# A change to a kernel

A Trainium2 kernel in raw Bass. Each change is traced through the code before it is run; then its result is given, and at the end why.

## The inputs

The reference program's inputs, by name, type and shape:

~~~text
x: float32 [6250, 256]
src: int32 [200000]
dst: int32 [200000]
edge_weight: float32 [200000]
L0_gnn_W: float32 [256, 256]
L0_mix_Wq: float32 [256, 256]
L0_mix_Wkv: float32 [512, 256]
L0_mix_Wproj: float32 [256, 256]
L0_mix_bproj: float32 [256]
L0_ffn_W_fx: float32 [256, 512]
L0_ffn_b_fx: float32 [512]
L0_ffn_W_x: float32 [256, 512]
L0_ffn_b_x: float32 [512]
L0_ffn_W_slice: float32 [64, 64]
L0_ffn_b_slice: float32 [64]
L0_ffn_W_q: float32 [64, 64]
L0_ffn_W_k: float32 [64, 64]
L0_ffn_W_v: float32 [64, 64]
L0_ffn_W_out: float32 [512, 256]
L0_ffn_b_out: float32 [256]
L0_ffn_temperature: float32 [1, 8, 1, 1]
L1_gnn_c1_w1: float32 [256, 256]
L1_gnn_c1_b1: float32 [256]
L1_gnn_c1_w2: float32 [256, 256]
L1_gnn_c1_b2: float32 [256]
L1_gnn_c1_g: float32 [256]
L1_gnn_c1_b: float32 [256]
L1_gnn_bn1_g: float32 [256]
L1_gnn_bn1_b: float32 [256]
L1_gnn_c2_w1: float32 [256, 256]
L1_gnn_c2_b1: float32 [256]
L1_gnn_c2_w2: float32 [256, 256]
L1_gnn_c2_b2: float32 [256]
L1_gnn_c2_g: float32 [256]
L1_gnn_c2_b: float32 [256]
L1_gnn_bn2_g: float32 [256]
L1_gnn_bn2_b: float32 [256]
L1_mix_wq: float32 [256, 256]
L1_mix_wk: float32 [256, 256]
L1_mix_wv: float32 [256, 256]
L1_mix_wo: float32 [256, 256]
L1_mix_bo: float32 [256]
L1_mix_ln_k_g: float32 [64]
L1_mix_ln_k_b: float32 [64]
L1_mix_ln_v_g: float32 [64]
L1_mix_ln_v_b: float32 [64]
L1_ffn_gamma: float32 [256]
L1_ffn_beta: float32 [256]
L1_ffn_Wr: float32 [256, 8]
L1_ffn_br: float32 [8]
L1_ffn_W1: float32 [8, 256, 512]
L1_ffn_b1: float32 [8, 512]
L1_ffn_W2: float32 [8, 512, 256]
L1_ffn_b2: float32 [8, 256]
~~~

## The kernel

This version passes the check below. Parts that the changes do not touch are left out, as marked.

~~~python
import concourse.bass as bass
from concourse import mybir
from contextlib import ExitStack, contextmanager
F32 = mybir.dt.float32
I32 = mybir.dt.int32
I16 = mybir.dt.int16
BF16 = mybir.dt.bfloat16
ALU = mybir.AluOpType
ACT = mybir.ActivationFunctionType
AX = mybir.AxisListType
P = 128
NODES = 6250
EDGES = 200000
C = 256
KC = C // P
TILES = -(-NODES // P)
LAST = NODES - (TILES - 1) * P
PADDED = TILES * P
# ... lines 19 to 30 left out
class Core:
    pass
def start_at_two(engine, *sems):
    for s in sems:
        engine.sem_inc(s, 2)
def ready(engine, sem, t):
    engine.wait_ge(sem, t + 3)
def free(engine, sem, t):
# ... lines 39 to 52 stand in the diff
        head(2 * i + 1, 1, i)
        tail(2 * i, 0, False)
        head(2 * i + 2, 0, i + 1)
        tail(2 * i + 1, 1, False)
    head(count - 1, 1, count // 2 - 1)
    tail(count - 2, 0, False)
    tail(count - 1, 1, True)
def interleaved(engine, count, head_a, head_b, tail_a, tail_b):
    def step(t, u):
        head_a(t + 1, 1 - u)
        tail_a(t, u)
        head_b(t + 1, 1 - u)
        tail_b(t, u)
    head_a(0, 0)
    head_b(0, 0)
    with engine.Fori(0, count // 2 - 1) as i:
# ... lines 69 to 75 left out
def no_head(t, u, i):
    pass
def no_tail(t, u, rows):
# ... lines 79 to 104 left out
def setup_stage(nc, k):
    with stage(nc) as (sb, pb, sem):
# ... lines 107 to 120 left out
        turned = pb("turned")
        deg_ps = pb("deg_ps")
        s_load, s_x, s_zero, s_const, s_iota = (sem(n) for n in ("dst_loaded", "x_loaded", "zeroed", "const_ready", "iota_ready"))
        s_f, s_part, s_lh, s_ends, s_turned, s_red, s_int, s_win = (sem(n) for n in (
            "dst_float", "parts_int", "parts_ready", "ends_ready", "ends_turned", "ends_reduced", "bounds_ready", "bounds_moved"))
        s_hot, s_free, s_deg, s_degs, s_r, s_half = (sem(n) for n in ("hot_ready", "hot_free", "deg_ready", "deg_copied", "root_ready", "half_ready"))
        with nc.Block() as block:
# ... lines 128 to 153 left out
            def _(dve):
# ... lines 155 to 166 left out
                ends_ps = turned[0:GROUPS // 2, :].rearrange("i (e j p) -> i e j p", e=2, j=2)
# ... lines 168 to 174 left out
                with dve.Fori(0, TRIPS) as i:
# ... lines 176 to 189 left out
            def _(pe):
# ... lines 191 to 193 left out
                for e in range(2):
                    for j in range(2):
                        last = nc.tensor.transpose(turned[0:GROUPS // 2, P * (2 * e + j):P * (2 * e + j + 1)],
# ... lines 197 to 199 left out
                with pe.Fori(0, TRIPS) as i:
# ... lines 201 to 208 left out
def edge_stage(nc, k, name, weighted, turn):
    gathered = turn * 256 * TRIPS
    with stage(nc) as (sb, pb, sem):
        edge = [sb(f"{name}_edge{b}", [P, 3, 16], I32) for b in range(2)]
        dest = [sb(f"{name}_dest{b}", [P, 16]) for b in range(2)]
        rows = sb(f"{name}_rows", [P, 2, SUB, C])
# ... lines 215 to 219 left out
        with nc.Block() as block:
            @block.sync
            def _(sp):
                with sp.Fori(0, TRIPS) as i:
# ... lines 224 to 229 left out
            def _(pool):
                with pool.Fori(0, TRIPS) as i:
# ... lines 232 to 242 left out
            def _(dve):
# ... lines 244 to 263 left out
                with dve.Fori(0, TRIPS) as i:
                    for b in range(2):
                        dve.wait_ge(s_edge[b], 16 * i + 16)
                        nc.vector.tensor_copy(dest[b][:, :], edge[b][:, 1, :]).then_inc(s_dest, 1)
                        for j in range(2):
                            first = dve.value_load(k.windows[0:1, bass.ds(8 * i + 4 * b + 2 * j, 1)], min_val=0, max_val=PADDED - 1)
                            end = dve.value_load(k.windows[0:1, bass.ds(8 * i + 4 * b + 2 * j + 1, 1)], min_val=1, max_val=PADDED)
# ... lines 271 to 277 left out
                            with dve.If(end > first + WINDOW):
                                with dve.Fori(first + WINDOW, end, WINDOW) as w:
# ... lines 280 to 286 left out
            def _(pe):
# ... lines 288 to 297 left out
                with pe.Fori(0, TRIPS) as i:
                    for b in range(2):
                        for j in range(2):
                            first = pe.value_load(k.windows[0:1, bass.ds(8 * i + 4 * b + 2 * j, 1)], min_val=0, max_val=PADDED - 1)
                            end = pe.value_load(k.windows[0:1, bass.ds(8 * i + 4 * b + 2 * j + 1, 1)], min_val=1, max_val=PADDED)
# ... lines 303 to 307 left out
                            with pe.If(end > first + WINDOW):
                                with pe.Fori(first + WINDOW, end, WINDOW) as w:
# ... lines 310 to 315 left out
def residents(nc, k, ctx):
# ... lines 317 to 341 left out
    k.s_stored = [ctx.enter_context(nc.semaphore(f"expert_rows_stored{u}")) for u in range(2)]
# ... lines 343 to 347 left out
    k.rows = wide[:, n:n + TILES * C].rearrange("p (t c) -> p t c", c=C)
# ... lines 349 to 355 left out
    def step(instruction):
        instruction.then_inc(s_step, 1)
        done[0] += 1
        dve.wait_ge(s_step, done[0])
# ... lines 360 to 372 left out
def first_stats_stage(nc, k):
    with stage(nc) as (sb, pb, sem):
        s_stats, s_step, s_rstd = (sem(f"in_{n}") for n in ("stats", "moment_steps", "rstd"))
        with nc.Block() as block:
            @block.vector
            def _(dve):
                with dve.Fori(0, TILES) as t:
# ... lines 380 to 387 left out
def keys_stage(nc, k):
    with stage(nc) as (sb, pb, sem):
# ... lines 390 to 392 left out
        xt = [sb(f"ky_xt{u}", [P, KC, P]) for u in range(2)]
# ... lines 394 to 400 left out
        turned = [pb(f"ky_turned{u}") for u in range(2)]
# ... lines 402 to 405 left out
        s_stored = [sem(f"ky_table_stored{u}") for u in range(2)]
        s_w, s_done, s_ctx, s_m = (sem(f"ky_{n}") for n in ("weights_loaded", "context_ready", "context_masked", "mix_ready"))
        s_xn, s_kept, s_turned, s_xt, s_row, s_kv, s_neg, s_exp, s_val, s_key, s_sum = (sem(f"ky_{n}") for n in (
            "rows_ready", "rows_kept", "rows_turned", "turned_copied", "table_row", "kv_ready", "negative_ready",
            "exp_ready", "value_copied", "key_ready", "context_added"))
        with nc.Block() as block:
            @block.sync
            def _(sp):
# ... lines 414 to 416 left out
                for u in range(2):
                    sp.sem_inc(s_stored[u], 16)
                def head(t, u, i):
                    ready(sp, s_row, t)
                    sp.dma_start(table_rows(k, t), row[u][:, :]).then_inc(s_stored[u], 16)
                pipelined(sp, head, no_tail)
                sp.wait_ge(s_stored[0], 16 + 16 * (TILES // 2 + 1))
                sp.wait_ge(s_stored[1], 16 + 16 * (TILES // 2))
            @block.gpsimd
            def _(pool):
                start_at_two(pool, s_kept)
                def head(t, u, i):
                    ready(pool, s_xn, t)
                    nc.gpsimd.tensor_copy(at(k.rows, t), xn[u][:, :]).then_inc(s_kept, 1)
                pipelined(pool, head, no_tail)
            @block.vector
            def _(dve):
                start_at_two(dve, s_xn, s_neg, s_key)
                def head(t, u, i):
                    free(dve, s_turned, t)
# ... lines 437 to 451 stand in the diff
                    nc.vector.tensor_tensor(ctx_t[:, a, :], context[:, a * P:(a + 1) * P], blocks[:, :], ALU.mult).then_inc(s_ctx, 1)
                nc.vector.tensor_copy(k.key_sum[:, :], keysum[:, 0:C])
                dve.wait_ge(s_m, 1)
                nc.vector.tensor_copy(k.mix0[:, :, :].rearrange("p k n -> p (k n)"), proj[:, :])
            @block.scalar
# ... lines 457 to 468 stand in the diff
                    nc.scalar.activation(val[u][:, :], kv[u][:, C:2 * C], ACT.Copy).then_inc(s_val, 1)
                    free(act, s_key, t)
                    nc.scalar.activation(exp[u][:, :], neg[u][:, :], ACT.Exp).then_inc(s_exp, 1)
                pipelined(act, head, tail)
            @block.tensor
            def _(pe):
                start_at_two(pe, s_turned, s_kv, s_sum)
                for bank in (context, keysum):
                    nc.tensor.matmul(bank[:, 0:C], k.zero_b[:, :], k.zero_wide[:, 0:C], start=True, stop=False, skip_group_check=True)
                pe.wait_ge(s_w, 48)
                def head(t, u, i):
                    ready(pe, s_xn, t)
                    free(pe, s_xt, t)
                    for a in range(KC):
                        last = nc.tensor.transpose(turned[u][:, a * P:(a + 1) * P], xn[u][:, a * P:(a + 1) * P], k.ident[:, :])
                    last.then_inc(s_turned, 1)
                    ready(pe, s_xt, t)
                    free(pe, s_key, t)
                    free(pe, s_val, t)
                    for a in range(KC):
                        last = nc.tensor.matmul(kv[u][:, :], xt[u][:, a, :], w[:, a, :], start=(a == 0), stop=(a == KC - 1))
                    last.then_inc(s_kv, 1)
                def tail(t, u, rows):
                    ready(pe, s_key, t)
                    ready(pe, s_val, t)
                    stop = rows == LAST
# ... lines 495 to 507 left out
def first_update_stage(nc, k):
    with stage(nc) as (sb, pb, sem):
# ... lines 510 to 523 left out
        turned = [pb(f"fu_turned{u}") for u in range(2)]
# ... lines 525 to 528 left out
        s_turned, s_rows_t, s_agg, s_q, s_neg, s_exp, s_phi, s_prod, s_sum, s_max, s_den, s_qn, s_qt, s_qnt, s_out, s_add, s_x, s_stats = (
            sem(f"fu_{n}") for n in ("rows_turned", "turned_copied", "sums_copied", "query_ready", "negative_ready", "exp_ready", "phi_ready",
                                     "product_ready", "denominator_summed", "denominator_guarded", "denominator_inverted", "query_scaled",
                                     "query_turned", "query_copied", "out_ready", "out_added", "x_updated", "stats_ready"))
        s_step, s_rstd, s_rows, s_att = (sem(f"fu_{n}") for n in ("moment_steps", "rstd", "rows_copied", "attention_biased"))
        with nc.Block() as block:
# ... lines 535 to 540 left out
            def _(pool):
                start_at_two(pool, s_rows)
                def head(t, u, i):
                    free(pool, s_turned, t)
                    nc.gpsimd.tensor_copy(rows_in[u][:, :], at(k.rows, t)).then_inc(s_rows, 1)
                pipelined(pool, head, no_tail)
                row_scale(nc, pool, k, s_step, s_rstd)
            @block.vector
            def _(dve):
                start_at_two(dve, s_neg, s_phi, s_prod, s_sum, s_max, s_den, s_qn, s_att, s_add, s_x, s_stats)
                dve.wait_ge(s_w, 48)
                def head(t, u, i):
# ... lines 553 to 558 stand in the diff
                    ready(dve, s_phi, t)
                    nc.vector.tensor_tensor(prod[u][:, :], phi[u][:, :], k.key_sum[:, :], ALU.mult).then_inc(s_prod, 1)
                    ready(dve, s_prod, t)
                    nc.vector.tensor_reduce(den[u][:, 0, :], prod[u][:, :].rearrange("p (h d) -> p h d", h=HEADS0), AX.X, ALU.add).then_inc(s_sum, 1)
                    ready(dve, s_sum, t)
                    nc.vector.tensor_scalar(den[u][:, 1, :], den[u][:, 0, :], 1e-6, None, ALU.max).then_inc(s_max, 1)
                    ready(dve, s_max, t)
                    nc.vector.reciprocal(den[u][:, 2, :], den[u][:, 1, :]).then_inc(s_den, 1)
                    ready(dve, s_den, t)
                    free(dve, s_qt, t)
# ... lines 569 to 575 stand in the diff
                    nc.vector.scalar_tensor_tensor(at(k.x, t), out[u][:, C:2 * C], col(k.norm, t), at(k.x, t), ALU.mult, ALU.add).then_inc(s_add, 1)
                    ready(dve, s_att, t)
                    ready(dve, s_add, t)
                    nc.vector.tensor_tensor(at(k.x, t), at(k.x, t), attended[u][:, :], ALU.add).then_inc(s_x, 1)
# ... lines 580 to 586 stand in the diff
            def _(act):
                start_at_two(act, s_agg, s_rows_t, s_exp, s_qnt)
                def head(t, u, i):
                    ready(act, s_turned, t)
                    free(act, s_q, t)
                    nc.scalar.activation(rows_t[u][:, :, :].rearrange("p k n -> p (k n)"), turned[u][:, 0:C], ACT.Copy).then_inc(s_rows_t, 1)
                    free(act, s_out, t)
                    nc.scalar.activation(agg_t[u][:, :, :], nodes(k, t), ACT.Copy).then_inc(s_agg, 1)
                    ready(act, s_neg, t)
                    nc.scalar.activation(exp[u][:, :], neg[u][:, :], ACT.Exp).then_inc(s_exp, 1)
                def tail(t, u, rows):
                    ready(act, s_qt, t)
                    free(act, s_out, t)
                    nc.scalar.activation(qn_t[u][:, :, :].rearrange("p k n -> p (k n)"), q_turned[u][:, 0:C], ACT.Copy).then_inc(s_qnt, 1)
                pipelined(act, head, tail)
            @block.tensor
            def _(pe):
                start_at_two(pe, s_turned, s_q, s_qt, s_out)
                pe.wait_ge(s_w, 48)
                def head(t, u, i):
                    ready(pe, s_rows, t)
                    free(pe, s_rows_t, t)
                    for a in range(KC):
                        last = nc.tensor.transpose(turned[u][:, a * P:(a + 1) * P], rows_in[u][:, a * P:(a + 1) * P], k.ident[:, :])
# ... lines 611 to 682 left out
def slices_stage(nc, k, token, logits):
    with stage(nc) as (sb, pb, sem):
        xn = [sb(f"sw_xn{u}", [P, C + 1]) for u in range(2)]
        xt = [sb(f"sw_xt{u}", [P, KC, P]) for u in range(2)]
# ... lines 687 to 691 left out
        turned = [pb(f"sw_turned{u}") for u in range(2)]
        s_one, s_xn, s_turned, s_xt, s_lg, s_biased, s_top, s_off, s_exp, s_sum, s_inv, s_soft, s_kept, s_tok = (sem(f"sw_{n}") for n in (
# ... lines 694 to 697 left out
        with nc.Block() as block:
# ... lines 699 to 701 left out
                def head(t, u, i):
                    pass
                def tail(t, u, rows):
                    ready(pool, s_soft, t)
                    nc.gpsimd.tensor_copy(at(k.soft, t), soft[u][:, :]).then_inc(s_kept, 1)
                pipelined(pool, head, tail)
            @block.vector
            def _(dve):
                start_at_two(dve, s_xn, s_biased, s_top, s_off, s_sum, s_inv, s_soft)
                for u in range(2):
                    nc.vector.memset(xn[u][:, C:C + 1], 1.0).then_inc(s_one, 1)
# ... lines 713 to 719 stand in the diff
                    ready(dve, s_biased, t)
                    nc.vector.tensor_reduce(top[u][:, :], by_head(logit[u][:, :]), AX.X, ALU.max).then_inc(s_top, 1)
# ... lines 722 to 727 stand in the diff
                    nc.vector.reciprocal(den[u][:, 1, :], den[u][:, 0, :]).then_inc(s_inv, 1)
                    ready(dve, s_inv, t)
# ... lines 730 to 736 stand in the diff
                def head(t, u, i):
                    ready(act, s_turned, t)
                    free(act, s_lg, t)
                    nc.scalar.activation(xt[u][:, :, :].rearrange("p k n -> p (k n)"), turned[u][:, 0:C], ACT.Copy).then_inc(s_xt, 1)
                def tail(t, u, rows):
                    ready(act, s_off, t)
                    free(act, s_soft, t)
                    nc.scalar.activation(exp[u][:, :], logit[u][:, :], ACT.Exp).then_inc(s_exp, 1)
                pipelined(act, head, tail)
            @block.tensor
            def _(pe):
# ... lines 748 to 750 left out
                def head(t, u, i):
                    ready(pe, s_xn, t)
                    free(pe, s_xt, t)
                    for a in range(KC):
                        last = nc.tensor.transpose(turned[u][:, a * P:(a + 1) * P], xn[u][:, a * P:(a + 1) * P], k.ident[:, :])
                    last.then_inc(s_turned, 1)
                    ready(pe, s_xt, t)
                    free(pe, s_biased, t)
                    for a in range(KC):
                        last = nc.tensor.matmul(logits[u][:, :], xt[u][:, a, :], k.w_slice[:, a, :], start=(a == 0), stop=(a == KC - 1))
                    last.then_inc(s_lg, 1)
                def tail(t, u, rows):
                    ready(pe, s_soft, t)
                    pe.wait_ge(s_one, 2)
                    for q in range(4):
                        last = nc.tensor.matmul(token[q][:, 0:C + 1], soft[u][0:rows, q * P:(q + 1) * P], xn[u][0:rows, :], start=False,
                                                stop=(rows == LAST), skip_group_check=True)
                    last.then_inc(s_tok, 1)
# ... lines 769 to 818 left out
                    def step(instruction):
                        instruction.then_inc(s_v, 1)
                        done[0] += 1
                        dve.wait_ge(s_v, done[0])
# ... lines 823 to 888 left out
def second_update_stage(nc, k):
    with stage(nc) as (sb, pb, sem):
# ... lines 891 to 893 left out
        turned = [pb(f"su_turned{u}") for u in range(2)]
        out = [pb(f"su_out{u}") for u in range(2)]
        s_w, s_zeros = sem("su_bias_loaded"), sem("su_zeros_stored")
        s_soft, s_turned, s_copied, s_out, s_add, s_x, s_stats, s_step, s_rstd = (sem(f"su_{n}") for n in (
            "softmax_copied", "softmax_turned", "turned_copied", "out_ready", "out_added", "x_updated", "stats_ready", "moment_steps", "rstd"))
        with nc.Block() as block:
# ... lines 900 to 906 left out
            def _(pool):
                start_at_two(pool, s_soft)
                def head(t, u, i):
                    free(pool, s_turned, t)
                    nc.gpsimd.tensor_copy(soft[u][:, :], at(k.soft, t)).then_inc(s_soft, 1)
                pipelined(pool, head, no_tail)
                row_scale(nc, pool, k, s_step, s_rstd)
            @block.vector
            def _(dve):
                start_at_two(dve, s_add, s_x, s_stats)
                dve.wait_ge(s_w, 16)
                def tail(t, u, rows):
                    ready(dve, s_out, t)
                    nc.vector.tensor_tensor(at(k.x, t), at(k.x, t), out[u][:, 0:C], ALU.add).then_inc(s_add, 1)
                    ready(dve, s_add, t)
                    nc.vector.tensor_tensor(at(k.x, t), at(k.x, t), bias[:, :], ALU.add).then_inc(s_x, 1)
                    ready(dve, s_x, t)
                    carry(dve, k)
                    row_stats(nc, k, t).then_inc(s_stats, 1)
                pipelined(dve, no_head, tail)
# ... lines 927 to 929 left out
            def _(act):
                start_at_two(act, s_copied)
                def head(t, u, i):
                    ready(act, s_turned, t)
                    free(act, s_out, t)
                    nc.scalar.activation(soft_t[u][:, :, :].rearrange("p k n -> p (k n)"), turned[u][:, :], ACT.Copy).then_inc(s_copied, 1)
                pipelined(act, head, no_tail)
            @block.tensor
            def _(pe):
                start_at_two(pe, s_turned, s_out)
                def head(t, u, i):
                    ready(pe, s_soft, t)
                    free(pe, s_copied, t)
                    for a in range(4):
                        last = nc.tensor.transpose(turned[u][:, a * P:(a + 1) * P], soft[u][:, a * P:(a + 1) * P], k.ident[:, :])
                    last.then_inc(s_turned, 1)
                def tail(t, u, rows):
                    ready(pe, s_copied, t)
                    free(pe, s_add, t)
                    for q in range(4):
                        last = nc.tensor.matmul(out[u][:, 0:C], soft_t[u][:, q, :], k.slices[:, q, :], start=(q == 0), stop=(q == 3))
                    last.then_inc(s_out, 1)
# ... lines 952 to 959 left out
def layer1_stage(nc, k, hk, product, keysum):
    with stage(nc) as (sb, pb, sem):
# ... lines 962 to 964 left out
        xt = [sb(f"la_xt{u}", [P, KC, P]) for u in range(2)]
# ... lines 966 to 971 left out
        turned = [pb(f"la_turned{u}") for u in range(2)]
        vp = [pb(f"la_v{u}") for u in range(2)]
        s_stored = [sem(f"la_table_stored{u}") for u in range(2)]
        s_w = sem("la_weights_loaded")
        s_xn, s_kept, s_turned, s_xt, s_h, s_pre, s_row, s_bn, s_mv, s_eps, s_rs, s_mid, s_kv, s_sum = (sem(f"la_{n}") for n in (
# ... lines 977 to 980 left out
        with nc.Block() as block:
            @block.sync
            def _(sp):
# ... lines 984 to 986 left out
                for u in range(2):
                    sp.sem_inc(s_stored[u], 16)
                def tail(t, u, rows):
                    ready(sp, s_row, t)
                    sp.dma_start(table_rows(k, t), row[u][:, :]).then_inc(s_stored[u], 16)
                pipelined(sp, no_head, tail)
                sp.wait_ge(s_stored[0], 16 + 16 * (TILES // 2 + 1))
                sp.wait_ge(s_stored[1], 16 + 16 * (TILES // 2))
# ... lines 995 to 997 left out
                def head(t, u, i):
                    ready(pool, s_xn, t)
                    nc.gpsimd.tensor_copy(at(k.rows, t), xn[u][:, :]).then_inc(s_kept, 1)
                def tail(t, u, rows):
                    ready(pool, s_mv, t)
                    carry(pool, k)
                    nc.gpsimd.tensor_scalar(rs[u][:, :], mv[u][:, :, 1], EPS, None, ALU.add).then_inc(s_eps, 1)
                    ready(pool, s_eps, t)
                    nc.gpsimd.tensor_tensor(rs[u][:, :], rs[u][:, :], k.half[:, 0:1].to_broadcast([P, 8]), ALU.pow).then_inc(s_rs, 1)
                pipelined(pool, head, tail)
            @block.vector
            def _(dve):
                start_at_two(dve, s_xn, s_pre, s_bn, s_mv, s_mid, s_kv)
                dve.wait_ge(s_w, 48)
                def head(t, u, i):
# ... lines 1013 to 1019 stand in the diff
                    for h in range(8):
                        src = hk[u][:, C + HD1 * h:C + HD1 * (h + 1)] if h < 4 else vp[u][:, HD1 * (h - 4):HD1 * (h - 3)]
                        last = nc.vector.bn_stats(bn[u][:, h, :], src)
                    last.then_inc(s_bn, 1)
                    ready(dve, s_bn, t)
                    free(dve, s_kv, t)
                    carry(dve, k)
                    for h in range(8):
                        last = nc.vector.bn_aggr(mv[u][:, h, :], bn[u][:, h, :])
                    last.then_inc(s_mv, 1)
                    ready(dve, s_mv, t)
# ... lines 1031 to 1041 stand in the diff
                def head(t, u, i):
# ... lines 1043 to 1051 stand in the diff
            def _(pe):
                start_at_two(pe, s_turned, s_h, s_sum)
                for bank in (product, keysum):
                    nc.tensor.matmul(bank[:, 0:C + KC], k.zero_b[:, :], k.zero_wide[:, 0:C + KC], start=True, stop=False, skip_group_check=True)
                pe.wait_ge(s_w, 48)
                def head(t, u, i):
                    ready(pe, s_xn, t)
                    free(pe, s_xt, t)
                    for a in range(KC):
                        last = nc.tensor.transpose(turned[u][:, a * P:(a + 1) * P], xn[u][:, a * P:(a + 1) * P], k.ident[:, :])
                    last.then_inc(s_turned, 1)
                    ready(pe, s_xt, t)
                    free(pe, s_mid, t)
                    for a in range(KC):
                        nc.tensor.matmul(hk[u][:, :], xt[u][:, a, :], w[:, a, 0:2 * C], start=(a == 0), stop=(a == KC - 1))
                    for a in range(KC):
                        last = nc.tensor.matmul(vp[u][:, 0:C], xt[u][:, a, :], w[:, a, 2 * C:3 * C], start=(a == 0), stop=(a == KC - 1))
                    last.then_inc(s_h, 1)
                def tail(t, u, rows):
                    ready(pe, s_kv, t)
                    stop = rows == LAST
# ... lines 1073 to 1112 left out
                    def step(instruction):
                        instruction.then_inc(s_v, 1)
                        done[0] += 1
                        dve.wait_ge(s_v, done[0])
# ... lines 1117 to 1168 left out
def convolve_stage(nc, k, name, w2_in, b2_in, gamma1, beta1, gamma2, beta2, scale, shift):
# ... lines 1170 to 1173 left out
    with stage(nc) as (sb, pb, sem):
# ... lines 1175 to 1182 left out
        with nc.Block() as block:
# ... lines 1184 to 1188 left out
            def _(dve):
                def tail(c, u, last_chunk):
                    ready(dve, s_h, c)
                    chunk_stats = stats[:, :, c:c + 1, :] if isinstance(c, int) else stats[:, :, bass.ds(c, 1), :]
                    carry(dve, k)
                    for a in range(KC):
                        last = nc.vector.bn_stats(chunk_stats[:, a, 0, :], chunk(c)[:, a, 0:SHORT if last_chunk else CHUNK])
                    last.then_inc(s_stats, 1)
                pipelined_chunks(dve, CHUNKS, no_head, tail)
            @block.scalar
            def _(act):
                start_at_two(act, s_h)
                act.wait_ge(s_w, 32)
                def tail(c, u, last_chunk):
                    ready(act, s_out, c)
                    for a in range(KC):
                        last = nc.scalar.activation(chunk(c)[:, a, :], out[u][a][:, 0:CHUNK], ACT.Identity, bias=b2[:, a:a + 1])
                    last.then_inc(s_h, 1)
                pipelined_chunks(act, CHUNKS, no_head, tail)
            @block.tensor
            def _(pe):
                start_at_two(pe, s_out)
                pe.wait_ge(s_w, 32)
                def head(c, u, i):
                    free(pe, s_h, c)
                    for a in range(KC):
                        for b in range(KC):
                            last = nc.tensor.matmul(out[u][a][:, 0:CHUNK], w2[:, b, a * P:(a + 1) * P], chunk(c)[:, b, :], start=(b == 0), stop=(b == KC - 1))
                    last.then_inc(s_out, 1)
                pipelined_chunks(pe, CHUNKS, head, no_tail)
# ... lines 1219 to 1235 left out
def table2_stage(nc, k, scale, shift):
    with stage(nc) as (sb, pb, sem):
# ... lines 1238 to 1243 left out
        s_stored = [sem(f"tb_table_stored{u}") for u in range(2)]
        s_w, s_h, s_out, s_pre, s_row = (sem(f"tb_{n}") for n in ("weights_loaded", "h_ready", "out_ready", "bias_added", "table_row"))
        with nc.Block() as block:
            @block.sync
            def _(sp):
                sp.dma_start(w1[:, :, :], k.ins["L1_gnn_c2_w1"].rearrange("(k p) n -> p k n", p=P)).then_inc(s_w, 16)
                sp.dma_start(b1[:, :], k.ins["L1_gnn_c2_b1"].partition_broadcast(P)).then_inc(s_w, 16)
                for u in range(2):
                    sp.sem_inc(s_stored[u], 16)
                def tail(t, u, rows):
                    ready(sp, s_row, t)
                    sp.dma_start(table_rows(k, t), row[u][:, :]).then_inc(s_stored[u], 16)
                pipelined(sp, no_head, tail)
                sp.wait_ge(s_stored[0], 16 + 16 * (TILES // 2 + 1))
                sp.wait_ge(s_stored[1], 16 + 16 * (TILES // 2))
            @block.vector
            def _(dve):
                start_at_two(dve, s_pre)
                dve.wait_ge(s_w, 32)
                def tail(t, u, rows):
                    ready(dve, s_out, t)
                    free(dve, s_row, t)
                    nc.vector.tensor_tensor(pre[u][:, :], out[u][:, 0:C], b1[:, :], ALU.add).then_inc(s_pre, 1)
                pipelined(dve, no_head, tail)
            @block.scalar
            def _(act):
                start_at_two(act, s_h, s_row)
                def head(t, u, i):
                    free(act, s_out, t)
# ... lines 1273 to 1283 stand in the diff
                pe.wait_ge(s_w, 32)
                def head(t, u, i):
                    ready(pe, s_h, t)
                    free(pe, s_pre, t)
                    for a in range(KC):
                        last = nc.tensor.matmul(out[u][:, 0:C], h_t[u][:, a, :], w1[:, a, :], start=(a == 0), stop=(a == KC - 1))
                    last.then_inc(s_out, 1)
                pipelined(pe, head, no_tail)
def third_update_stage(nc, k, scale, shift):
    with stage(nc) as (sb, pb, sem):
# ... lines 1294 to 1296 left out
        xt = [sb(f"tu_xt{u}", [P, KC, P]) for u in range(2)]
        res = [sb(f"tu_res{u}", [P, C]) for u in range(2)]
        turned = [pb(f"tu_turned{u}") for u in range(2)]
# ... lines 1300 to 1302 left out
        s_h, s_xn, s_turned, s_xt, s_out, s_res, s_relu, s_add, s_x, s_stats, s_step, s_rstd = (sem(f"tu_{n}") for n in (
            "h_ready", "rows_copied", "turned", "rows_turned_copied", "out_ready", "residual_added", "relu_added", "out_added", "x_updated",
            "stats_ready", "moment_steps", "rstd"))
        with nc.Block() as block:
# ... lines 1307 to 1310 left out
            def _(pool):
                start_at_two(pool, s_xn)
                def head(t, u, i):
                    free(pool, s_turned, t)
                    free(pool, s_res, t)
                    nc.gpsimd.tensor_copy(xn[u][:, :], at(k.rows, t)).then_inc(s_xn, 1)
                pipelined(pool, head, no_tail)
                row_scale(nc, pool, k, s_step, s_rstd)
            @block.vector
            def _(dve):
                start_at_two(dve, s_res, s_relu, s_add, s_x, s_stats)
                dve.wait_ge(s_w, 16)
                def head(t, u, i):
                    ready(dve, s_turned, t)
                    ready(dve, s_xn, t)
                    free(dve, s_relu, t)
                    nc.vector.tensor_tensor(res[u][:, :], turned[u][:, 0:C], xn[u][:, :], ALU.add).then_inc(s_res, 1)
                def tail(t, u, rows):
                    ready(dve, s_res, t)
                    nc.vector.scalar_tensor_tensor(at(k.x, t), res[u][:, :], 0.0, at(k.x, t), ALU.max, ALU.add).then_inc(s_relu, 1)
                    ready(dve, s_relu, t)
                    ready(dve, s_out, t)
                    nc.vector.tensor_tensor(at(k.x, t), at(k.x, t), out[u][:, 0:C], ALU.add).then_inc(s_add, 1)
                    ready(dve, s_add, t)
                    nc.vector.tensor_tensor(at(k.x, t), at(k.x, t), bias[:, :], ALU.add).then_inc(s_x, 1)
# ... lines 1336 to 1342 stand in the diff
            def _(act):
                start_at_two(act, s_h, s_xt)
                def head(t, u, i):
                    free(act, s_turned, t)
                    for a in range(KC):
                        last = nc.scalar.activation(h_t[u][:, a, :], nodes(k, t)[:, a, :], ACT.Identity, bias=shift[:, a:a + 1], scale=scale[:, a:a + 1])
                    last.then_inc(s_h, 1)
                    ready(act, s_turned, t)
                    free(act, s_out, t)
                    nc.scalar.activation(xt[u][:, :, :].rearrange("p k n -> p (k n)"), x_turned[u][:, 0:C], ACT.Copy).then_inc(s_xt, 1)
                pipelined(act, head, no_tail)
            @block.tensor
            def _(pe):
                start_at_two(pe, s_turned, s_out)
                def head(t, u, i):
                    ready(pe, s_h, t)
                    ready(pe, s_xn, t)
                    free(pe, s_xt, t)
                    free(pe, s_res, t)
                    for a in range(KC):
                        nc.tensor.transpose(turned[u][:, a * P:(a + 1) * P], h_t[u][:, a, :], k.ident[:, :])
# ... lines 1364 to 1366 left out
                def tail(t, u, rows):
                    ready(pe, s_xt, t)
                    free(pe, s_add, t)
                    for a in range(KC):
                        last = nc.tensor.matmul(out[u][:, 0:C], xt[u][:, a, :], k.mix1[:, a, :], start=(a == 0), stop=(a == KC - 1))
                    last.then_inc(s_out, 1)
                pipelined(pe, head, tail)
def router_stage(nc, k):
    E = EXPERTS
    with stage(nc) as (sb, pb, sem):
# ... lines 1377 to 1382 left out
        xt = [sb(f"ro_xt{u}", [P, KC, P]) for u in range(2)]
        logit = sb("ro_logit", [P, TILES, E])
        turned = [pb(f"ro_turned{u}") for u in range(2)]
        logits = [pb(f"ro_logits{u}") for u in range(2)]
        s_w = sem("ro_weights_loaded")
        s_z, s_zg, s_xn, s_turned, s_xt, s_kept, s_lg, s_logit = (sem(f"ro_{n}") for n in (
            "z_ready", "scaled", "rows_ready", "rows_turned", "turned_copied", "turned_kept", "logits_ready", "bias_added"))
        with nc.Block() as block:
# ... lines 1391 to 1397 left out
            def _(pool):
                start_at_two(pool, s_kept)
                def head(t, u, i):
                    ready(pool, s_xn, t)
                    nc.gpsimd.tensor_copy(at(k.rows, t), xn[u][:, :]).then_inc(s_kept, 1)
                pipelined(pool, head, no_tail)
            @block.vector
            def _(dve):
# ... lines 1406 to 1409 left out
                    normalise(nc, k, z[u][:, :], t).then_inc(s_z, 1)
                    ready(dve, s_z, t)
                    free(dve, s_xn, t)
                    nc.vector.tensor_tensor(zg[u][:, :], z[u][:, :], gb[:, 0, :], ALU.mult).then_inc(s_zg, 1)
                    ready(dve, s_zg, t)
                    free(dve, s_turned, t)
                    free(dve, s_kept, t)
                    nc.vector.tensor_tensor(xn[u][:, :], zg[u][:, :], gb[:, 1, :], ALU.add).then_inc(s_xn, 1)
# ... lines 1418 to 1424 stand in the diff
                def head(t, u, i):
                    ready(act, s_turned, t)
                    free(act, s_lg, t)
                    nc.scalar.activation(xt[u][:, :, :].rearrange("p k n -> p (k n)"), turned[u][:, 0:C], ACT.Copy).then_inc(s_xt, 1)
                pipelined(act, head, no_tail)
            @block.tensor
            def _(pe):
                start_at_two(pe, s_turned, s_lg)
                pe.wait_ge(s_w, 64)
                def head(t, u, i):
                    ready(pe, s_xn, t)
                    free(pe, s_xt, t)
                    for a in range(KC):
                        last = nc.tensor.transpose(turned[u][:, a * P:(a + 1) * P], xn[u][:, a * P:(a + 1) * P], k.ident[:, :])
                    last.then_inc(s_turned, 1)
                def tail(t, u, rows):
                    ready(pe, s_xt, t)
                    free(pe, s_logit, t)
                    for a in range(KC):
                        last = nc.tensor.matmul(logits[u][:, 0:E], xt[u][:, a, :], wr[:, a, :], start=(a == 0), stop=(a == KC - 1))
                    last.then_inc(s_lg, 1)
# ... lines 1446 to 1456 left out
        before = sb("pl_before", [P, P])
# ... lines 1458 to 1469 left out
                def step(instruction):
                    instruction.then_inc(s_v, 1)
                    done[0] += 1
                    dve.wait_ge(s_v, done[0])
# ... lines 1474 to 1559 left out
def scatter_stage(nc, k, w1, w2, b1, s_w):
    with stage(nc) as (sb, pb, sem):
# ... lines 1562 to 1564 left out
        with nc.Block() as block:
# ... lines 1566 to 1572 left out
            def _(dve):
                start_at_two(dve, s_slot)
                def head(t, u, i):
                    free(dve, s_done, t)
                    nc.vector.tensor_copy(slot[u][:, :], at(k.slot, t)).then_inc(s_slot, 1)
                pipelined(dve, head, no_tail)
            @block.scalar
            def _(act):
                start_at_two(act, s_row)
                def head(t, u, i):
                    free(act, s_done, t)
                    nc.scalar.activation(row[u][:, :], at(k.rows, t), ACT.Copy).then_inc(s_row, 1)
                pipelined(act, head, no_tail)
# ... lines 1586 to 1588 left out
                def head(t, u, i):
                    ready(pool, s_row, t)
                    carry(pool, k)
                    ready(pool, s_slot, t)
                    carry(pool, k)
                    for r in range(2):
                        nc.gpsimd.indirect_dma_start(out=k.expert_in, out_offset=bass.IndirectOffsetOnAxis(ap=slot[u][:, r:r + 1], axis=0),
                                                     in_=row[u][:, :], in_offset=None).then_inc(k.s_scattered[u], 16)
                def tail(t, u, rows):
                    pool.wait_ge(k.s_scattered[u], 16 * (t - u) + 32)
                    pool.sem_inc(s_done, 1)
                pipelined(pool, head, tail)
def multiply_stage(nc, k, cut, w1, w2, b1, b2, s_w):
    with stage(nc) as (sb, pb, sem):
        rows = [cut(C) for u in range(2)]
# ... lines 1604 to 1608 left out
        turned = [pb(f"ex_turned{u}") for u in range(2)]
# ... lines 1610 to 1614 left out
        s_turned, s_rows_t, s_up, s_pre, s_hid, s_ht, s_hid_t, s_down, s_y, s_done = (sem(f"ex_{n}") for n in (
            "rows_turned", "turned_copied", "up_ready", "bias_added", "hidden_ready", "hidden_turned", "hidden_copied", "down_ready", "y_ready", "y_stored"))
        slots = lambda dram, t: dram[t * P:(t + 1) * P, :] if isinstance(t, int) else dram[bass.ds(t * P, P), :]
        def expert(engine, t):
            at_t = slice(t, t + 1) if isinstance(t, int) else bass.ds(t, 1)
            return engine.value_load(k.expert_of[0:1, at_t], min_val=0, max_val=EXPERTS - 1)
        with nc.Block() as block:
            @block.sync
            def _(sp):
                sp.dma_start(b2.rearrange("p e n -> p (e n)"), k.ins["L1_ffn_b2"].rearrange("e n -> (e n)").partition_broadcast(P)).then_inc(s_b2, 16)
                with sp.Fori(0, SLOT_TILES // 2) as i:
# ... lines 1626 to 1630 left out
            def _(pool):
                start_at_two(pool, s_done)
                with pool.Fori(0, SLOT_TILES // 2) as i:
                    for u in range(2):
                        ready(pool, s_y, 2 * i + u)
                        carry(pool, k)
                        nc.gpsimd.dma_start(slots(k.expert_out, 2 * i + u), y[u]).then_inc(k.s_stored[u], 16)
                        pool.wait_ge(k.s_stored[u], 16 * i + 16)
                        pool.sem_inc(s_done, 1)
            @block.scalar
            def _(act):
                start_at_two(act, s_rows_t, s_hid)
                def copy_turned(t, u):
                    ready(act, s_turned, t)
                    free(act, s_up, t)
                    nc.scalar.activation(rows_t[u].rearrange("p a n -> p (a n)"), turned[u][:, 0:C], ACT.Copy).then_inc(s_rows_t, 1)
# ... lines 1647 to 1674 left out
            def _(pe):
# ... lines 1676 to 1678 left out
                def turn_rows(t, u):
# ... lines 1680 to 1682 left out
                    for a in range(KC):
                        last = nc.tensor.transpose(turned[u][:, a * P:(a + 1) * P], rows[u][:, a * P:(a + 1) * P], k.ident[:, :])
# ... lines 1685 to 1708 left out
def return_stage(nc, k, cut):
    with stage(nc) as (sb, pb, sem):
# ... lines 1711 to 1716 left out
        with nc.Block() as block:
            @block.gpsimd
            def _(pool):
                def head(t, u, i):
                    ready(pool, s_slot, t)
                    carry(pool, k)
                    free(pool, s_both, t)
                    carry(pool, k)
                    for r in range(2):
                        nc.gpsimd.indirect_dma_start(out=y[u][r], out_offset=None, in_=k.expert_out,
                                                     in_offset=bass.IndirectOffsetOnAxis(ap=slot[u][:, r:r + 1], axis=0)).then_inc(k.s_returned[u], 16)
                pipelined(pool, head, no_tail)
# ... lines 1729 to 1731 left out
                def head(t, u, i):
                    free(dve, s_both, t)
                    nc.vector.tensor_copy(slot[u][:, :], at(k.slot, t)).then_inc(s_slot, 1)
# ... lines 1735 to 1745 left out
            def _(sp):
                for u in range(2):
                    sp.sem_inc(s_out[u], 16)
                def tail(t, u, rows):
                    ready(sp, s_both, t)
                    out = k.out[t * P:t * P + rows, :] if isinstance(t, int) else k.out[bass.ds(t * P, P), :]
                    sp.dma_start(out, both[u][0:rows, :]).then_inc(s_out[u], 16)
                pipelined(sp, no_head, tail)
# ... lines 1754 to 1835 left out
~~~

## The check

Each version is built for the chip and then run in the instruction-level simulator with its race detector on. The run must end, and the outputs must be finite and agree with the reference within bounds. A version can fail by a data race, a semaphore race, a deadlock, NaN or inf, wrong values, a read of memory that it has not written, or a refusal by the build. The simulator fills memory that was never written with NaN and refuses most reads of bytes that still belong to an earlier tile.

## Change 1, to the kernel above

~~~diff
--- before.py
+++ after.py
@@ -39,14 +39,35 @@
     engine.wait_ge(sem, t + 1)
 def carry(engine, k):
     engine.sem_inc(k.carried, 1)
-def pipelined(engine, head, tail):
-    head(0, 0, 0)
-    with engine.Fori(0, TILES // 2) as i:
-        head(2 * i + 1, 1, i)
-        tail(2 * i, 0, P)
-        head(2 * i + 2, 0, i + 1)
-        tail(2 * i + 1, 1, P)
-    tail(TILES - 1, 0, LAST)
+def pipelined(engine, head, tail, ahead=1, middle=None, late=None):
+    def heads(t, u, i):
+        head(t, u, i)
+        if late:
+            late(t, u, i)
+    def step(t, u, i, then):
+        head(t + ahead, then, i)
+        if middle:
+            middle(t, u, P)
+        if late:
+            late(t + ahead, then, i)
+        tail(t, u, P)
+    def end(t, u, rows):
+        if middle:
+            middle(t, u, rows)
+        tail(t, u, rows)
+    for t in range(ahead):
+        heads(t, t, 0)
+    if ahead == 1:
+        with engine.Fori(0, TILES // 2) as i:
+            step(2 * i, 0, i, 1)
+            step(2 * i + 1, 1, i + 1, 0)
+    else:
+        with engine.Fori(0, TILES // 2 - 1) as i:
+            step(2 * i, 0, i + 1, 0)
+            step(2 * i + 1, 1, i + 1, 1)
+        step(TILES - 3, 0, TILES // 2, 0)
+        end(TILES - 2, 1, P)
+    end(TILES - 1, 0, LAST)
 def pipelined_chunks(engine, count, head, tail):
     head(0, 0, 0)
     with engine.Fori(0, count // 2 - 1) as i:
@@ -437,15 +458,16 @@
                     free(dve, s_row, t)
                     free(dve, s_kept, t)
                     normalise(nc, k, xn[u][:, :], t).then_inc(s_xn, 1)
-                def tail(t, u, rows):
+                def negative(t, u, rows):
                     ready(dve, s_kv, t)
                     free(dve, s_exp, t)
                     nc.vector.tensor_scalar(neg[u][:, :], kv[u][:, 0:C], 0.0, None, ALU.min).then_inc(s_neg, 1)
+                def tail(t, u, rows):
                     ready(dve, s_exp, t)
                     ready(dve, s_val, t)
                     free(dve, s_sum, t)
                     nc.vector.scalar_tensor_tensor(key[u][:, :], kv[u][:, 0:C], 0.0, exp[u][:, :], ALU.max, ALU.add).then_inc(s_key, 1)
-                pipelined(dve, head, tail)
+                pipelined(dve, no_head, tail, ahead=2, middle=negative, late=head)
                 dve.wait_ge(s_done, 1)
                 dve.wait_ge(s_w, 48)
                 for a in range(KC):
@@ -457,12 +479,12 @@
             def _(act):
                 start_at_two(act, s_xt, s_row, s_exp, s_val)
                 def head(t, u, i):
+                    ready(act, s_turned, t)
+                    free(act, s_kv, t)
+                    nc.scalar.activation(xt[u][:, :, :].rearrange("p k n -> p (k n)"), turned[u][:, 0:C], ACT.Copy).then_inc(s_xt, 1)
                     ready(act, s_xn, t)
                     act.wait_ge(s_stored[u], 16 * i + 16)
                     nc.scalar.activation(row[u][:, :], xn[u][:, :], ACT.Copy, scale=col(k.norm, t)).then_inc(s_row, 1)
-                    ready(act, s_turned, t)
-                    free(act, s_kv, t)
-                    nc.scalar.activation(xt[u][:, :, :].rearrange("p k n -> p (k n)"), turned[u][:, 0:C], ACT.Copy).then_inc(s_xt, 1)
                 def tail(t, u, rows):
                     ready(act, s_neg, t)
                     free(act, s_sum, t)
@@ -553,6 +575,7 @@
                     ready(dve, s_q, t)
                     free(dve, s_exp, t)
                     nc.vector.tensor_scalar(neg[u][:, :], query[u][:, 0:C], 0.0, None, ALU.min).then_inc(s_neg, 1)
+                def rest(t, u, i):
                     ready(dve, s_exp, t)
                     free(dve, s_qn, t)
                     nc.vector.scalar_tensor_tensor(phi[u][:, :], query[u][:, 0:C], 0.0, exp[u][:, :], ALU.max, ALU.add).then_inc(s_phi, 1)
@@ -569,7 +592,7 @@
                     nc.vector.tensor_tensor(qn[u][:, :].rearrange("p (h d) -> p h d", h=HEADS0),
                                             phi[u][:, :].rearrange("p (h d) -> p h d", h=HEADS0),
                                             den[u][:, 2, :].unsqueeze(2).to_broadcast([P, HEADS0, HD0]), ALU.mult).then_inc(s_qn, 1)
-                def tail(t, u, rows):
+                def update(t, u, rows):
                     ready(dve, s_out, t)
                     nc.vector.tensor_tensor(attended[u][:, :], out[u][:, 0:C], bias[:, :], ALU.add).then_inc(s_att, 1)
                     carry(dve, k)
@@ -580,7 +603,7 @@
                     ready(dve, s_x, t)
                     carry(dve, k)
                     row_stats(nc, k, t).then_inc(s_stats, 1)
-                pipelined(dve, head, tail)
+                pipelined(dve, head, no_tail, ahead=2, middle=update, late=rest)
                 ready(dve, s_stats, TILES - 1)
                 row_moments(nc, dve, k, s_step)
             @block.scalar
@@ -713,7 +736,7 @@
                 def head(t, u, i):
                     free(dve, s_tok, t)
                     normalise(nc, k, xn[u][:, 0:C], t).then_inc(s_xn, 1)
-                def tail(t, u, rows):
+                def logits_less_maximum(t, u, rows):
                     ready(dve, s_lg, t)
                     free(dve, s_off, t)
                     nc.vector.tensor_tensor(logit[u][:, :], logits[u][:, :], k.b_slice[:, :], ALU.add).then_inc(s_biased, 1)
@@ -722,6 +745,7 @@
                     ready(dve, s_top, t)
                     free(dve, s_soft, t)
                     nc.vector.tensor_tensor(by_head(logit[u][:, :]), by_head(logit[u][:, :]), wide(top[u][:, :]), ALU.subtract).then_inc(s_off, 1)
+                def tail(t, u, rows):
                     ready(dve, s_exp, t)
                     nc.vector.tensor_reduce(den[u][:, 0, :], by_head(exp[u][:, :]), AX.X, ALU.add).then_inc(s_sum, 1)
                     ready(dve, s_sum, t)
@@ -730,7 +754,7 @@
                     free(dve, s_tok, t)
                     free(dve, s_kept, t)
                     nc.vector.tensor_tensor(by_head(soft[u][:, :]), by_head(exp[u][:, :]), wide(den[u][:, 1, :]), ALU.mult).then_inc(s_soft, 1)
-                pipelined(dve, head, tail)
+                pipelined(dve, no_head, tail, middle=logits_less_maximum, late=head)
             @block.scalar
             def _(act):
                 start_at_two(act, s_xt, s_exp)
@@ -1013,7 +1037,7 @@
                     free(dve, s_turned, t)
                     free(dve, s_kept, t)
                     normalise(nc, k, xn[u][:, :], t).then_inc(s_xn, 1)
-                def tail(t, u, rows):
+                def statistics(t, u, rows):
                     ready(dve, s_h, t)
                     free(dve, s_row, t)
                     nc.vector.tensor_tensor(pre[u][:, :], hk[u][:, 0:C], b1[:, :], ALU.add).then_inc(s_pre, 1)
@@ -1031,11 +1055,12 @@
                     free(dve, s_sum, t)
                     nc.vector.tensor_tensor(by_head(kv[u][:, 0:C]), by_head(hk[u][:, C:2 * C]), wide(mv[u][:, 0:4, 0]), ALU.subtract)
                     nc.vector.tensor_tensor(by_head(kv[u][:, C:2 * C]), by_head(vp[u][:, 0:C]), wide(mv[u][:, 4:8, 0]), ALU.subtract).then_inc(s_mid, 1)
+                def tail(t, u, rows):
                     ready(dve, s_mid, t)
                     ready(dve, s_rs, t)
                     nc.vector.tensor_tensor(by_head(kv[u][:, :]), by_head(kv[u][:, :]), rs[u][:, :].unsqueeze(2).to_broadcast([P, 8, HD1]),
                                             ALU.mult).then_inc(s_kv, 1)
-                pipelined(dve, head, tail)
+                pipelined(dve, no_head, tail, ahead=2, middle=statistics, late=head)
             @block.scalar
             def _(act):
                 start_at_two(act, s_xt, s_row)
@@ -1043,9 +1068,9 @@
                     ready(act, s_turned, t)
                     free(act, s_h, t)
                     nc.scalar.activation(xt[u][:, :, :].rearrange("p k n -> p (k n)"), turned[u][:, 0:C], ACT.Copy).then_inc(s_xt, 1)
-                    act.wait_ge(s_stored[u], 16 * i + 16)
                 def tail(t, u, rows):
                     ready(act, s_pre, t)
+                    act.wait_ge(s_stored[u], 8 * (t - u) + 16)
                     nc.scalar.activation(row[u][:, :], pre[u][:, :], ACT.Relu).then_inc(s_row, 1)
                 pipelined(act, head, tail)
             @block.tensor
@@ -1273,11 +1298,11 @@
                     for a in range(KC):
                         last = nc.scalar.activation(h_t[u][:, a, :], nodes(k, t)[:, a, :], ACT.Relu, bias=shift[:, a:a + 1], scale=scale[:, a:a + 1])
                     last.then_inc(s_h, 1)
-                    act.wait_ge(s_stored[u], 16 * i + 16)
                 def tail(t, u, rows):
                     ready(act, s_pre, t)
+                    act.wait_ge(s_stored[u], 8 * (t - u) + 16)
                     nc.scalar.activation(row[u][:, :], pre[u][:, :], ACT.Relu).then_inc(s_row, 1)
-                pipelined(act, head, tail)
+                pipelined(act, head, tail, ahead=2)
             @block.tensor
             def _(pe):
                 start_at_two(pe, s_out)
@@ -1336,7 +1361,7 @@
                     ready(dve, s_x, t)
                     carry(dve, k)
                     row_stats(nc, k, t).then_inc(s_stats, 1)
-                pipelined(dve, head, tail)
+                pipelined(dve, head, tail, ahead=2)
                 ready(dve, s_stats, TILES - 1)
                 row_moments(nc, dve, k, s_step)
             @block.scalar
@@ -1418,7 +1443,7 @@
                 def tail(t, u, rows):
                     ready(dve, s_lg, t)
                     nc.vector.tensor_tensor(at(logit, t), logits[u][:, 0:E], br[:, :], ALU.add).then_inc(s_logit, 1)
-                pipelined(dve, head, tail)
+                pipelined(dve, head, tail, ahead=2)
             @block.scalar
             def _(act):
                 start_at_two(act, s_xt)
~~~

### Trace

**1. The diff, in order.**
- `pipelined`: gains `ahead`, `middle`, `late`. The loop is rebuilt.
- keys, vector: `tail` splits into `negative` and `tail`. It runs with `ahead=2, middle=negative, late=head`. Touches xn, neg, kv, key.
- keys, scalar: the `xt` copy moves before the `row` activation.
- first update, vector: `head` splits into `head` and `rest`, and `tail` becomes `update`. `ahead=2`.
- slices, vector: split into `logits_less_maximum` and `tail`. `ahead=1, late=head`.
- layer1, vector: split into `statistics` and `tail`. `ahead=2, late=head`.
- layer1, scalar: the `s_stored` wait moves to `tail` as `8 * (t - u) + 16`.
- table2, scalar: the same move, plus `ahead=2`.
- third update, vector: `ahead=2`, with head and tail bodies unchanged.
- router, vector: `ahead=2`, with bodies unchanged.

**2. `pipelined` indices.** TILES = 49 and LAST = 106.
- `ahead=1`: head 0, then for i = 0..23 heads 2i+1 and 2i+2 with tails 2i and 2i+1, then tail 48. The third argument is i for odd tiles and i+1 for even ones, as before.
- `ahead=2`: heads 0 and 1. The loop runs i = 0..22, with heads 2i+2 and 2i+3 (last 46, 47) and tails 2i and 2i+1 (last 45). Then head 48 with tail 46, `end` 47, `end` 48 with 106 rows.

Every tile occurs once, and the slot is its parity. The crucial property is the order: with `ahead=2` and no `middle`/`late`, `head(t+2)` is issued before `tail(t)` on the same engine.

**3. Semaphore arithmetic.** `ready` waits for t+3 and `free` for t+1. A semaphore starting at 2 reads t+3 once tile t is done, so `free(t)` demands that tile t-2 be done. Hence any `free` in `head(t+2)` demands tile t. It is safe only where tile t's increment does not come from a later `tail(t)` on that engine.

**4. keys.** Vector order: head 0, head 1, then negative(t), head(t+2), tail(t).
- Does head(2) wait on its own tail? It frees `s_turned`, `s_row` and `s_kept`, made by tensor, scalar and gpsimd for tile 0.
- Scalar `head(0)` copies xt, then writes row 0 (`s_stored[0]` starts at 16, and 16 is needed). kv 0 follows and negative(0) passes.
- Middle trip t: kv(t) needs key(t-2), issued already. Exp(t) follows scalar `head(t+1)`, which needs xn(t+1), written one step earlier.
- The neg slot is guarded by `free(dve, s_exp, t)`, the kv bank by `free(pe, s_key, t)`.

No cycle appears. The scalar swap is harmless because row and xt are independent.

**5. first update.** Order: head 0, rest 0, head 1, rest 1, then head(t+2), update(t), rest(t+2).
- head(t+2) needs query t+2 and `free(dve, s_exp, t+2)`, that is exp t, already consumed by rest(t).
- The query matmul lines are left out. On the printed lines, scalar `head(t+2)` needs out(t) and follows its `tail(t)`, which needs qn(t) turned; `rest(t)` has issued qn(t) by then.
- update(t) waits for out(t), whose scalar input `qn_t` is made by `tail(t)` after `head(t+1)`, and `head(t+1)` has its neg(t+1).
- `free(dve, s_qn, t)` in rest(t+2) asks for qn(t), from rest(t), earlier in order.

The printed lines show no cycle.

**6. slices.** Order: head 0, then middle(t), head(t+1), tail(t). head(t+1) frees `s_tok` for t-1, which needs soft(t-1) from tail(t-1), already issued. exp(t) follows scalar `head(t+1)`, fed by xn(t+1), issued just before. `logit[u]` is rewritten at t+2 after soft(t), and soft(t) follows `ready(dve, s_exp, t)`. Closed.

**7. layer1.** Order: statistics(t), head(t+2), tail(t). head(t+2) frees `s_turned` and `s_kept` of tile t, from tensor and gpsimd. rs(t) comes from the gpsimd tail after its head(t+1), and xn(t+1) exists. `s_mid` of tile t-2, needed by tensor `head(t)`, is in statistics(t-2), already past. For the store wait with t = 2i+u, `8 * (t - u) + 16` = 16i+16; at t = 48 it is 400, the initial 16 plus 24 stores. The value is the old one, placed before the row write it guards.

**8. table2.** Scalar head(t+2) waits `free(act, s_out, ...)`, meaning out(t). Tensor `head(t)` makes it from h(t) and pre(t-2), and pre(t-2) needs row(t-4). All of these precede it. This lead of two is satisfied.

**9. third update.** Vector `head` contains `free(dve, s_relu, t)`, and `.then_inc(s_relu, 1)` stands only in the vector `tail`. Does head(t+2) then wait on a tail issued after it?
- `start_at_two(dve, s_res, s_relu, ...)` sets `s_relu` to 2.
- head(0) needs 1 and head(1) needs 2: both pass.
- i = 0: `step(0, 0, 1, 0)` calls `head(2, 0, 1)`, which waits `s_relu >= 3`.
- The third increment is relu of tile 0 in `tail(0)`, the next call on the same queue.

The Trainium skill states that the vector queue is strict FIFO, so `tail(0)` cannot overtake the wait. Could another engine raise `s_relu`? The printed scalar and tensor parts only raise `s_h`, `s_xt`, `s_turned` and `s_out`; gpsimd starts `s_xn`. The name is local to this stage's `sem(...)` and the vector engine initialises it, so the unseen lines give no sign of a second writer. The wait follows from `res` having two slots, with `tail(0)` the only reader of `res[0]`. The vector engine stops at head(2).

**10. router.** head(t+2) frees `s_xn`, `s_turned` and `s_kept` of tile t. `s_xn` of tile t was issued by head(t), the others by tensor and gpsimd. `tail` raises only `s_logit`, which the printed part of head does not wait for. A few head lines are left out. This stage lies after the stop anyway.

**11. Weighing.** The earlier stages show no unordered access, and the indices cover all tiles. The third update's vector engine waits for an increment behind it in its own queue, on every schedule. A deadlock is forecast there, at `head(2)` with `s_relu` at 2 against 3.

Verdict before the run: it deadlocks (chance of passing: 3 in 100).

### Result

The version deadlocked.

~~~text
DeadlockException: Deadlock detected!
simulate(): machine quiescent with 14 timeline(s) still parked — deadlock:
  Core 0: DVE waits for an instruction of its own.
  The program has branches, so an instruction said to be still to come may never run.
  Core 0: DVE is stuck at I-6855 (TensorTensor, kernel.py:1352): tu_relu_added (Sem136) is 2 and must be >= 3. DVE I-6863 (TensorScalarPtr, kernel.py:1355) would add 1, but comes 2 instructions after this wait, on the same engine; 4 more instructions would add to it.
  Core 0: SP is stuck at I-7097 (EventSemaphore, just after kernel.py:1334): barrier_Pool_Activation_PE_DVE_SP_release (Sem97) is 0 and must be >= 1. PL I-7100 (EventSemaphore, just before kernel.py:119) would add 4, but comes 8 instructions after I-9100, where PL is stuck; 12 more instructions would add to it.
  Core 0: PL is stuck at I-9100 (FusedRegOps, just before kernel.py:1341): tu_residual_added (Sem137) is 4 and must be >= 5. DVE I-6855 (TensorTensor, kernel.py:1352) would add 1, but DVE is stuck at it; 2 more instructions would add to it.
  Core 0: ACT is stuck at I-7022 (EventSemaphore, just before kernel.py:1377): tu_turned (Sem140) is 6 and must be >= 7. PE I-7056 (Matmult, kernel.py:1390) adds 1 on each pass of its loop, an
~~~

## Trying a fix

Step 9 found this fault: DVE I-6855 in `head(2)` needs `tu_relu_added` at 3, it is 2, and I-6863 behind it adds the third. The relu must go before `head(t+2)`; as `middle` it does, and `ahead=2` stays. No other printed stage repeats the slip.

~~~diff
--- before.py
+++ after.py
@@ -1351,7 +1351,8 @@
                     free(dve, s_relu, t)
                     nc.vector.tensor_tensor(res[u][:, :], turned[u][:, 0:C], xn[u][:, :], ALU.add).then_inc(s_res, 1)
-                def tail(t, u, rows):
+                def positive(t, u, rows):
                     ready(dve, s_res, t)
                     nc.vector.scalar_tensor_tensor(at(k.x, t), res[u][:, :], 0.0, at(k.x, t), ALU.max, ALU.add).then_inc(s_relu, 1)
+                def tail(t, u, rows):
                     ready(dve, s_relu, t)
                     ready(dve, s_out, t)
@@ -1362,5 +1363,5 @@
                     carry(dve, k)
                     row_stats(nc, k, t).then_inc(s_stats, 1)
-                pipelined(dve, head, tail, ahead=2)
+                pipelined(dve, no_head, tail, ahead=2, middle=positive, late=head)
                 ready(dve, s_stats, TILES - 1)
                 row_moments(nc, dve, k, s_step)
~~~

Each trip now runs relu(t), `head(t+2)`, `tail(t)`, so `free(dve, s_relu, t+2)` counts an increment already issued. `head(t+2)` also needs turned(t+2), which follows tensor `tail(t)`; that needs add(t-2), made one trip or more earlier. The residual slot is still guarded, and the tail still waits for relu(t) before the next write of `k.x`. The router, also at `ahead=2` and partly left out, has not run yet and is the main remaining risk. Chance of passing: 90 in 100.

The patched version passed the check.

The run confirms that the third update no longer stops and that the router, at `ahead=2` with some lines left out, passes too; the patched version was not run on a chip. The patch cures the fault: relu(t) frees the `res` slot before `head(t+2)` waits for it. It gives up only the order of residual add t+2 ahead of relu(t), which two slots cannot allow; the other adds of tile t still follow `head(t+2)`.

## Why change 1 failed

The rule that decides the case is that VectorE's queue is strict FIFO, as the Trainium skill's tensor-engine and PSUM pages state: a wait cannot be met by an increment behind it in the same queue.

In the earlier kernel `pipelined` ran `tail(2 * i, 0, P)` before `head(2 * i + 2, 0, i + 1)`, so the increment came first. A chip would hang too (not run).

The trace in hindsight. The forecast was right, and step 9 decided it through the real cause, which the message confirms. The patched version keeps the other stages unchanged and settles for the check the open points of steps 4 to 8 and 10. Step 5 rested on left-out query matmul lines and step 10 on left-out head lines; step 9 also reasoned past unseen lines on a second writer of `s_relu`, which the message now bears out. The runs showed no second fault.

To carry over. When a pipeline's lead on one in-order engine grows from one tile to two with two slots, check every wait in `head(t + 2)`: an increment it needs for tile t must not come from a `tail(t)` issued later on that same engine, nor from another engine that itself waits for that `tail(t)`.
